# A change to a kernel

A Trainium2 kernel in raw Bass. Each change is traced through the code before it is run; then its result is given, and at the end why.

## The inputs

From the reference program:

~~~python
kernel_name = 'mk_adj_resnorm_d4_adj_r2_ae16e1'
~~~

The reference program's inputs, by name, type and shape:

~~~text
x: float32 [16, 512, 128]
adj: float32 [512, 512]
L0_gnn_alpha_train: float32 [512]
L0_gnn_w: float32 [128, 128]
L0_gnn_d: float32 [128]
L0_gnn_fc_in_w: float32 [128, 128]
L0_gnn_fc_in_b: float32 [128]
L1_gnn_W1: float32 [256, 128]
L1_gnn_b1: float32 [256]
L1_gnn_g1: float32 [256]
L1_gnn_be1: float32 [256]
L1_gnn_W2: float32 [128, 256]
L1_gnn_b2: float32 [128]
L1_gnn_g2: float32 [128]
L1_gnn_be2: float32 [128]
L2_gnn_W: float32 [128, 384]
L3_gnn_W: float32 [128, 128]
L3_gnn_a: float32 [256, 1]
~~~

## The kernel

This version passes the check below. Parts that the changes do not touch are left out, as marked.

~~~python
from contextlib import ExitStack
from math import factorial
import concourse.bass as bass
from concourse import mybir
F32 = mybir.dt.float32
F32R = mybir.dt.float32r
BF16 = mybir.dt.bfloat16
ALU = mybir.AluOpType
ACT = mybir.ActivationFunctionType
AX = mybir.AxisListType
P = 128
B, N, D = 16, 512, 128
NT = N // P
STEPS = 8
DT = 1.0 / STEPS
BABY = 3
H, HD = 4, D // 4
CH = 256 // P
EPS = 1e-5
MASKED = -1.0e30
CREDIT = 2
SLOPE = 0.2
def after(b, per, k=None):
    return (b + CREDIT) * per + (per if k is None else k)
def hold(eng, gate):
    eng.sem_inc(gate, 1)
def flat(ap):
    return ap.rearrange("p a b -> p (a b)")
# ... lines 29 to 34 left out
def setup_constants(nc, ctx, m, ins, bank):
    def sb(name, shape, dt=F32):
        return ctx.enter_context(nc.sbuf_tensor(name, shape, dt))
    m.X = sb("X", [P, B, NT, D])
    m.ident = sb("ident", [P, P])
    m.identb = sb("identb", [P, P], BF16)
    m.neg_half = sb("neg_half", [P, 16])
    m.mask_ij = sb("mask_ij", [P, NT, N], BF16)
    m.mask_ji = sb("mask_ji", [P, NT, N], BF16)
# ... lines 44 to 60 left out
def batch_flat(X, b):
    return X[:, bass.ds(b, 1)].rearrange("p a t d -> p (a t d)")
class Norm:
    def __init__(self, nc, ctx, m, name):
        self.m = m
        self.stats = [ctx.enter_context(nc.sbuf_tensor(f"{name}_stats{k}", [P, 4, 6], F32)) for k in range(2)]
# ... lines 67 to 70 left out
        self.gate = ctx.enter_context(nc.semaphore(f"{name}_gate"))
        self.s_stats, self.s_aggr, self.s_eps, self.s_rstd, self.s_x = (
            ctx.enter_context(nc.semaphore(f"{name}_{x}")) for x in ("stats", "aggr", "eps", "rstd", "x"))
# ... lines 74 to 122 left out
def layer0(nc, m, ins, bank, L1):
    GB = 2
    groups = B // GB
    with ExitStack() as own:
        def sb(name, shape, dt=F32):
            return own.enter_context(nc.sbuf_tensor(name, shape, dt))
        sems = []
        def sem(name):
            sems.append(nc.alloc_semaphore("l0_" + name))
            return sems[-1]
# ... lines 133 to 141 left out
        G = [sb(f"G{k}", [P, BABY, NT, GB * D]) for k in range(2)]
# ... lines 143 to 168 left out
        junk = in_G("junk", [P, N])
# ... lines 170 to 175 left out
        col = sb("col", [P, 5, NT])
        coef = sb("coef", [P, 9])
        Y = sb("Y", [P, 2, NT])
# ... lines 179 to 209 left out
        gate = sem("gate")
        x_st = [sem(f"x_staged{k}") for k in range(GB)]
        x_hi = sem("x_high")
        x_lo = sem("x_low")
# ... lines 214 to 265 left out
        def _(sp):
# ... lines 267 to 305 left out
        def _(act):
# ... lines 307 to 332 left out
            def step(s, par, alive, nth):
                for what, k in order_of(s, "ACT"):
# ... lines 335 to 387 left out
                    elif what == "#v":
                        act.wait_ge(wa_c, 3)
                        for n, f in enumerate((1.0, 1.0 / (1.0 - SLOPE))):
                            act.activation(m.wB[n][:], m.WX[:, D + n:D + n + 1].broadcast_to([P, P]), ACT.Copy,
                                           scale=f).then_inc(wb_c, 1)
# ... lines 393 to 423 left out
        def _(pool):
# ... lines 425 to 468 left out
        def _(dve):
# ... lines 470 to 514 left out
            def step(s, par, alive, nth):
                for what, k in order_of(s, "DVE"):
# ... lines 517 to 595 left out
                    elif what == "#Y":
                        dve.wait_ge(t_Yr, 1)
                        for t in range(NT):
                            dve.wait_ge(v_Y2, t)
                            dve.tensor_tensor_reduce(out=dY[:].rearrange("p t d -> p (t d)"), in0=psum_y[2][:], in1=L[:, t],
                                                     scale=1.0, scalar=0.0, op0=ALU.mult, op1=ALU.add,
# ... lines 602 to 638 left out
                    elif what == "#w":
# ... lines 640 to 647 left out
                        dve.tensor_copy(L1.W3T[:], bank[3][:, 0:D]).then_inc(wt_c, 1)
                    elif what == "#v":
                        dve.wait_ge(wa_ps, 1)
                        for n, (col, f) in enumerate(((0, 1.0), (1, 1.0 - SLOPE), (1, SLOPE))):
                            dve.tensor_scalar(m.WX[:, D + n:D + n + 1], bank[3][:, col:col + 1], f, None, ALU.mult).then_inc(wa_c, 1)
                    elif what == "#D":
                        dve.wait_ge(t_AT, NT)
                        dve.wait_ge(v_mij, 1)
                        for t in range(NT):
                            s_ = slice(t * P, t * P + P)
                            dve.tensor_tensor(A[:, t, s_], A[:, t, s_], m.ident[:], ALU.add).then_inc(v_As, 1)
# ... lines 659 to 682 left out
        def _(pe):
# ... lines 684 to 700 left out
            pe.transpose(bank[7][:, 0:D], w_sb[:], m.ident[:]).then_inc(t_wT, 1)
# ... lines 702 to 706 left out
            def step(s, par, alive, nth):
                for what, k in order_of(s, "PE"):
                    if what in STAGE and not alive[STAGE[what]]:
                        continue
                    if what == "y":
# ... lines 712 to 718 left out
                        else:
                            pe.wait_ge(x_lo, after(b, 1))
# ... lines 721 to 755 left out
                    elif what == "#R":
                        n = RV_FIRST[k - 1]
                        pe.wait_ge(v_R, 9 - n)
                        pe.matmul(bank[7][:, 0:(8 - n) * D], RV[:, n], flat(RV[:, n:8]), start=True, stop=True).then_inc(t_R, 1)
                    elif what == "#Q":
                        pe.wait_ge(v_R, 9)
                        pe.wait_ge(fc_in, 16)
                        for n, (rv, out) in enumerate(Q_BANKS):
                            pe.matmul(out, fc[:], flat(rv), start=True, stop=True).then_inc(t_Q, 1)
                    elif what == "#C":
                        pe.wait_ge(c_bB, 1)
                        for n, (rv, out) in enumerate(C_BANKS):
                            pe.wait_ge(c_Q, n + 1)
                            pe.matmul(out, bB[:], flat(rv), start=True, stop=True).then_inc(t_cB, 1)
# ... lines 770 to 788 left out
                    elif what == "#w":
                        pe.wait_ge(la_w_in, 2 * 16)
                        pe.wait_ge(g_sb, after(B - 1, NT))
                        for n, w in enumerate((L1.w1, L1.w2)):
                            for c in range(CH):
                                pe.transpose(bank[4][:, (n * CH + c) * P:(n * CH + c + 1) * P], w[:, c],
                                             m.ident[:]).then_inc(la_w_ps, 1)
                        pe.wait_ge(w3_in, 2 * 16)
                        pe.transpose(bank[3][:, 0:D], m.WX[:, 0:D], m.ident[:]).then_inc(wt_ps, 1)
                    elif what == "#v":
                        pe.wait_ge(wt_c, 1)
                        pe.matmul(bank[3][:, 0:2], L1.W3T[:], L1.a3[:], start=True, stop=True).then_inc(wa_ps, 1)
# ... lines 801 to 834 left out
class Layer1:
    def __init__(self, nc, m):
        self.first = nc.sbuf_base
        self.at = nc.sbuf_base
        def at(name, shape, dt=F32):
# ... lines 840 to 849 left out
        self.st1 = at("st1", [P, CH, B, 6])
        self.st2 = at("st2", [P, 1, B, 6])
# ... lines 852 to 856 left out
        self.w1 = at("w1", [P, CH, D])
# ... lines 858 to 861 left out
        self.at = 170304
# ... lines 863 to 865 left out
        self.at = 221952
# ... lines 867 to 872 left out
def layer1_rest(nc, ctx, m, bank, L1):
    with ExitStack() as own:
        own.enter_context(nc.sbuf_tensor("layer1_kept", [P, (L1.kept - L1.first) // 4], F32))
# ... lines 876 to 878 left out
def batch_norm_affine(nc, m, name, st, par, aff, channels):
    with ExitStack() as own:
# ... lines 881 to 888 left out
        def _(dve):
# ... lines 890 to 898 left out
        def _(pool):
            pool.wait_ge(agg, channels)
            pool.tensor_scalar(ve[:], mv[:, :, 1], EPS, 1.0, ALU.add, ALU.mult).then_inc(root, 1)
            pool.wait_ge(root, 1)
            pool.tensor_tensor(ve[:], ve[:], m.neg_half[:, 0:channels], ALU.pow).then_inc(root, 1)
def layer1_second(nc, m, bank, W2T, par2, Hb, aff1, O, st2):
    with ExitStack() as own:
        hf = [own.enter_context(nc.sbuf_tensor(f"hf{k}", [P, CH, N], F32)) for k in range(2)]
        relu = own.enter_context(nc.semaphore("relu"))
        o_ps, o_sb, o_st = (own.enter_context(nc.semaphore(f"o_{x}")) for x in ("in_psum", "out", "stats"))
        block = own.enter_context(nc.Block())
        @block.scalar
        def _(act):
            act.sem_inc(relu, CREDIT * CH)
            def step(s, par, alive, nth):
                act.wait_ge(o_ps, after(s - 2, 1))
                for c in range(CH):
                    act.activation(hf[par][:, c], Hb[:, c, bass.ds(s, 1)].rearrange("p a n -> p (a n)"), ACT.Relu,
                                   scale=aff1[:, 0, c:c + 1], bias=aff1[:, 1, c:c + 1]).then_inc(relu, 1)
            pairs(act, B, 1, step)
        @block.vector
        def _(dve):
            dve.sem_inc(o_sb, CREDIT)
            def step(s, par, alive, nth):
                if alive[0]:
                    dve.wait_ge(o_ps, after(s, 1))
                    dve.tensor_scalar(O[:, bass.ds(s, 1)].rearrange("p a n -> p (a n)"), bank[par][:],
                                      par2[:, 0, 0:1], None, ALU.add).then_inc(o_sb, 1)
# ... lines 927 to 933 left out
        def _(pe):
            pe.sem_inc(o_ps, CREDIT)
            def step(s, par, alive, nth):
# ... lines 937 to 940 left out
                last.then_inc(o_ps, 1)
            pairs(pe, B, 1, step)
def staged(text):
    return [(word.split(":")[0], int(word.split(":")[1])) for word in text.split()]
def layer3(nc, own, m, bank, out, rl1_at, ready):
    at = [172352]
    def sb(name, shape, dt=F32):
        return own.enter_context(nc.sbuf_tensor(name, shape, dt))
# ... lines 949 to 955 left out
    def sem(name):
        return own.enter_context(nc.semaphore("c_" + name))
# ... lines 958 to 962 left out
    junk = [over(f"junk3{k}", [P, N], BF16) for k in range(2)]
# ... lines 964 to 967 left out
    mx = [over(f"mx3{k}", [P, NT]) for k in range(2)]
    em = [over(f"em{k}", [P, 2, NT]) for k in range(2)]
    rec = [over(f"rec3{k}", [P, NT]) for k in range(2)]
    at[0] = 205120
# ... lines 972 to 974 left out
    S1, S2_REST, S2_SLOPE = D + 1, D + 2, D + 3
    const = sem("const")
    x_f = sem("x_copied")
    x_ps = sem("x_turned"); x_c = sem("xT_out"); x_hi = sem("xT_high")
    wh_ps = sem("Wh_in_psum"); wh_c = sem("Wh_out")
    s2_ps = sem("s2_rows"); s1_ps = sem("s1_rows")
    s_mx = sem("row_max")
# ... lines 982 to 986 left out
    rcp = sem("reciprocal")
# ... lines 988 to 990 left out
    gate = sem("gate")
    LAST = B - 1
    out_bank = [bank[6], bank[7]]
    PE_ORDER = staged("w0:1 q2:2 w1:1 q3:2 a3:3 i:1 x:0 a0:2 j:0 a1:2 q0:1 q1:1 a2:2")
    ACT_ORDER = staged("L3:2 E0:2 W0:1 W1:1 E1:2 XR:0 G:1 L0:1 L1:1 X:0 L2:1")
    DVE_ORDER = staged("m0:0 m1:0 d0:2 e0:1 e1:1 r0:2 m2:0 e2:1 e3:1 m3:0 r1:2 d1:2 c0:0 c1:0 r2:2 r3:2 b:2 B:2")
# ... lines 997 to 1013 left out
    def sync(sp):
# ... lines 1015 to 1027 left out
        for k in range(2):
            sp.wait_ge(stored[k], 16 + 16 * (B // 2))
# ... lines 1030 to 1034 left out
    def pool_constants(pool):
        pool.sem_inc(x_f, CREDIT)
# ... lines 1037 to 1041 left out
    def pool_copy(pool, s, par, first=False):
        pool.wait_ge(x_ps, after(s - 2, 1))
        pool.wait_ge(ready["X"], after(s, 4))
# ... lines 1045 to 1047 left out
        pool.tensor_copy(flat(Xf[par][:]), batch_flat(m.X, s)).then_inc(x_f, 1)
    def pool_last_root(pool):
        rstd, aggr = norm.rstd[1], norm.aggr[1]
        pool.wait_ge(norm.s_x, after(LAST - 2, 4))
        for h in range(2):
# ... lines 1053 to 1055 left out
            pool.tensor_scalar(rstd[:, two], aggr[:, two, 1], EPS, 1.0, ALU.add, ALU.mult).then_inc(last_eps, 1)
            pool.wait_ge(last_eps, h + 1)
            pool.tensor_tensor(rstd[:, two], rstd[:, two], m.neg_half[:, 0:2], ALU.pow).then_inc(last_rstd, 1)
    def pool_norm(pool, b, par, copied):
        pool.wait_ge(x_f, after(copied, 1))
# ... lines 1061 to 1072 left out
        pairs(pool, B, 4, step, first=4)
    def act_credits(act):
        act.sem_inc(x_c, CREDIT)
        act.sem_inc(x_hi, CREDIT)
# ... lines 1077 to 1080 left out
    def act_items(act):
        def item(name, b, par, nth):
            what, k = name[0], int(name[1]) if name[-1].isdigit() else 0
            if name == "XR":
                act.wait_ge(x_ps, after(b, 1))
                act.wait_ge(s2_ps, after(b - 1, 1))
                act.copy(xTr[:], x_bank(b)[:]).then_inc(x_hi, 1)
            elif what == "X":
                act.wait_ge(x_ps, after(b, 1))
                act.wait_ge(s1_ps, after(b - 2, 1))
                act.wait_ge(wh_ps, after(b - 2, 2))
                act.copy(xT[par][:], x_bank(b)[:]).then_inc(x_c, 1)
# ... lines 1093 to 1104 left out
            elif what == "G":
                act.wait_ge(e_m, after(b, 2))
                act.wait_ge(r_ps, after(b - 2, NT))
                for t in range(NT):
                    act.activation(dg[par][:, t], m.identb[:], ACT.Copy,
                                   scale=em[par][:, 1, t:t + 1]).then_inc(d_g, 1)
# ... lines 1111 to 1115 left out
    def act_last(act, item):
        item("L3", LAST, 1, LAST // 2)
        item("E0", LAST, 1, LAST // 2)
# ... lines 1119 to 1122 left out
    def dve_credits(dve):
        dve.sem_inc(s_mx, CREDIT * NT)
        dve.sem_inc(e_m, CREDIT * 2)
        dve.sem_inc(e_s, CREDIT * NT)
        dve.sem_inc(rcp, CREDIT * 2)
        dve.sem_inc(res, CREDIT * NT)
        norm.credit_dve(dve)
    def dve_items(dve):
        def item(name, b, par, nth):
            what, k = name[0], int(name[1]) if name[-1].isdigit() else 0
            if what == "m":
                dve.wait_ge(s2_ps, after(b, 1))
                dve.wait_ge(s_mx, after(b, NT, k - 1))
                hold(dve, gate)
                dve.tensor_tensor_reduce(out=junk[k % 2][:], in0=s2_bank(b)[:], in1=m.mask_ij[:, k],
                                         scale=1.0, scalar=3.0 * MASKED, op0=ALU.add, op1=ALU.max,
                                         accum_out=mx[par][:, k:k + 1]).then_inc(s_mx, 1)
            elif what == "e":
# ... lines 1141 to 1144 left out
                dve.scalar_tensor_tensor(out=pr[par][:, k], in0=bank[4 + k % 2][:],
                                         scalar=Wh[par][:, k, S2_SLOPE:S2_SLOPE + 1], in1=rl[par][:, k],
                                         op0=ALU.add, op1=ALU.add).then_inc(e_s, 1)
            elif name == "c0":
                dve.wait_ge(s_mx, after(b, NT))
                dve.wait_ge(wh_c, after(b, 2))
                dve.scalar_tensor_tensor(out=em[par][:, 0], in0=Wh[par][:, :, S1], scalar=SLOPE - 1.0, in1=mx[par][:],
                                         op0=ALU.mult, op1=ALU.subtract).then_inc(e_m, 1)
            elif name == "c1":
                dve.wait_ge(e_m, after(b, 2, 1))
                dve.wait_ge(d_g, after(b - 2, NT))
                dve.scalar_tensor_tensor(out=em[par][:, 1], in0=mx[par][:], scalar=-SLOPE, in1=em[par][:, 0],
                                         op0=ALU.mult, op1=ALU.min).then_inc(e_m, 1)
            elif what == "d":
                dve.wait_ge(av, after(b, NT, 2 * k + 2))
                dve.wait_ge(res, after(b - 2, NT))
                dve.reciprocal(rec[par][:, 2 * k:2 * k + 2],
                               out_bank[k][:, 0:2 * (D + 2)].rearrange("p (t d) -> p t d", t=2)[:, :, 0]
                               ).then_inc(rcp, 1)
            elif what == "r":
                h, t = divmod(k, 2)
                if t == 0:
                    dve.wait_ge(rcp, after(b, 2, h + 1))
                    dve.wait_ge(stored[par], (nth + 1) * 16)
                dve.scalar_tensor_tensor(out=r[par][:, k], in0=out_bank[h][:, t * (D + 2) + 1:t * (D + 2) + D + 1],
                                         scalar=rec[par][:, k:k + 1], in1=tile_of(m.X, b, k),
                                         op0=ALU.mult, op1=ALU.add).then_inc(res, 1)
# ... lines 1172 to 1174 left out
            elif what == "B":
                norm.aggregate(dve, b + CREDIT, par)
        return item
    def dve_last(dve, item):
        for h in range(2):
            for name in (f"d{h}", f"r{2 * h}", f"r{2 * h + 1}"):
                item(name, LAST, 1, LAST // 2)
# ... lines 1182 to 1185 left out
            hold(dve, gate)
# ... lines 1187 to 1189 left out
        for h in range(2):
            dve.wait_ge(last_rstd, h + 1)
            hold(dve, gate)
# ... lines 1193 to 1195 left out
    def pe_credits(pe):
        for s in (x_ps, s2_ps, s1_ps):
# ... lines 1198 to 1201 left out
    def pe_items(pe):
        def item(name, b, par, nth):
            what, k = name[0], int(name[1]) if name[-1].isdigit() else 0
            if what == "x":
                pe.wait_ge(x_f, after(b, 1))
                if is_batch(b, 0):
                    pe.wait_ge(*ready["score banks"])
                if is_batch(b, 1):
                    pe.wait_ge(*ready["second wide"])
                pe.wait_ge(wh_c, after(b - 1, 2))
                for t in range(NT):
                    last = pe.transpose(x_bank(b)[:, t * P:t * P + P], Xf[par][:, t], m.ident[:])
                last.then_inc(x_ps, 1)
            elif what == "w":
                pe.wait_ge(x_c, after(b, 1))
                pe.wait_ge(x_hi, after(b, 1))
                if is_batch(b, 0) and k == 1:
                    pe.wait_ge(s_mx, after(0, NT))
                if is_batch(b, 1) and k == 0:
                    pe.wait_ge(*ready["second wide"])
# ... lines 1222 to 1226 left out
            elif what == "j":
                pe.wait_ge(x_hi, after(b, 1))
                pe.wait_ge(s_mx, after(b - 1, NT))
                if is_batch(b, 1):
                    pe.wait_ge(*ready["second wide"])
                pe.matmul(s2_bank(b)[:], wB[1][:], xTr[:], start=True, stop=True).then_inc(s2_ps, 1)
            elif what == "i":
# ... lines 1234 to 1236 left out
                if is_batch(b, 1):
                    pe.wait_ge(*ready["second wide"])
                pe.matmul(s1_bank(b)[:], wB[0][:], xT[par][:], start=True, stop=True).then_inc(s1_ps, 1)
            elif what == "a":
                h, t = divmod(k, 2)
                one_by_one = isinstance(b, int) and b == LAST
                pe.wait_ge(ex, after(b, 2, 1 if one_by_one else 2))
                pe.wait_ge(res, after(b - 1, NT, 2 * h + 2))
                if is_batch(b, 0):
                    for done in ready["ring"]:
# ... lines 1247 to 1254 left out
            elif what == "q":
# ... lines 1256 to 1261 left out
                pe.matmul(bank[4 + k % 2][:], m.identb[:], m.mask_ji[:, k], start=True, stop=False)
                pe.matmul(bank[4 + k % 2][:], onesb[:], flat(dg[par][:]), start=False, stop=True).then_inc(r_ps, 1)
        return item
# ... lines 1265 to 1269 left out
    third.pe_order, third.act_order, third.dve_order = PE_ORDER, ACT_ORDER, DVE_ORDER
    return third
def layers2_3(nc, m, bank, wide, out):
    SCALE = float(HD) ** -0.5
    TILES = H * NT
    EXPS = H * 2
    with ExitStack() as own:
        def sb(name, shape, dt=F32):
            return own.enter_context(nc.sbuf_tensor(name, shape, dt))
        def sem(name):
            return own.enter_context(nc.semaphore(name))
        W, Wr, ones, qk_st, mask_q = m.W2, m.Wr, m.ones_hd, m.qk_st, m.mask_q
        Xf = [sb(f"Xb{k}", [P, NT, D]) for k in range(2)]
        xT = [sb(f"xT{k}", [P, N]) for k in range(2)]
        xTr = [sb(f"xT_{h}", [P, N], F32R) for h in ("hi", "lo")]
        qkT_at = nc.sbuf_base
        qkT = [sb(f"qkT{k}", [P, 4, N], F32R) for k in range(2)]
        Q_LO, Q_HI, K_HI, K_LO = range(4)
        q_st, k_st = qk_st[:, 0], qk_st[:, 1]
# ... lines 1289 to 1295 stand in the diff
                [sb(f"prob1{h}", [P, NT, N]) for h in range(2)] + late]
        half_sum = [sb(f"half_sum{h}", [P, 2, N]) for h in range(H)]
        oT = sb("oT", [P, N])
        denT = sb("denT", [P, N])
        rec = sb("rec", [P, NT, H, 1])
        r = sb("rb", [P, NT, D])
        on = sb("on", [P, N])
        norm1 = Norm(nc, own, m, "n1")
        norm = Norm(nc, own, m, "n2")
        bn = sem("bn_applied"); b_ps = sem("bn_turned"); res1 = sem("residual1")
        x_f = sem("x_in_place")
        x_ps = sem("x_turned"); x_hi = sem("xT_high"); x_c = sem("xT_out"); x_lo = sem("xT_low")
        q_ps = sem("q_in_psum"); q_hi = sem("q_high"); q_lo = sem("q_low")
        k_ps = sem("k_in_psum"); k_hi = sem("k_high"); k_lo = sem("k_low")
# ... lines 1310 to 1317 stand in the diff
        o_c = sem("outT_out"); d_c = sem("denominatorT_out")
        o_ps = sem("out_turned"); d_ps = sem("denominator_turned")
        rcp = sem("reciprocal"); o_n = sem("out_divided"); o_r = sem("residual")
        gate = sem("gate")
        STACKED = 3 * 16
        third = layer3(nc, own, m, bank, out, qkT_at,
                       {"O": (bn, after(B - 1, 1)), "X": norm.s_x, "score banks": (s_mx, after(B - 1, TILES)),
# ... lines 1325 to 1343 stand in the diff
                for name, back in items:
                    if alive[back]:
                        act_on(name, s - back, (par + back) % 2, s, alive)
            pairs(eng, B, depth, step, last=last)
        def tail(text, items, second, third_item):
            backs = dict(items)
            for word in text.split():
                name, b = word.split(".")
                b = int(b)
                if name[0] == "3":
# ... lines 1354 to 1360 stand in the diff
                sp.sem_inc(row_in[h], CREDIT * 16)
                sp.sem_inc(stacked[h], CREDIT * STACKED)
            def transfer(name, b, bp, s, alive):
                h = int(name[2])
# ... lines 1365 to 1374 stand in the diff
                    sp.wait_ge(k_lo, after(b, 1))
                    hold(sp, gate)
                    for g, (q, k) in enumerate(((Q_HI, K_HI), (Q_HI, K_LO), (Q_LO, K_HI))):
                        sp.dma_start(qk_st[g * HD:(g + 1) * HD, :, h].bitcast(F32),
                                     qkT[bp][h * HD:(h + 1) * HD, q:k + 1:k - q].bitcast(F32)).then_inc(stacked[h], 16)
            run(sp, SP_ORDER, transfer)
# ... lines 1381 to 1387 stand in the diff
                n.credit_pool(pool)
            def work(name, b, bp, s, alive):
                if name == "g1":
                    norm1.root_and_shift(pool, b + CREDIT, bp)
                elif name == "g2":
                    norm.root_and_shift(pool, b + CREDIT, bp)
                elif name == "X":
                    pool.wait_ge(norm1.s_x, after(b, 4))
                    hold(pool, gate)
                    pool.tensor_copy(batch_flat(m.X, b), flat(Xf[bp][:])).then_inc(x_f, 1)
                elif name == "xl":
                    pool.wait_ge(x_c, after(b, 1))
                    pool.wait_ge(k_ps, after(b - 1, 1))
                    pool.tensor_tensor(xTr[1][:], xT[bp][:], xTr[0][:].bitcast(F32), ALU.subtract).then_inc(x_lo, 1)
                elif name[0] == "S":
                    h = int(name[1])
                    pool.wait_ge(t_exp, after(b, EXPS, 2 * h + 2))
# ... lines 1405 to 1430 stand in the diff
                n.credit_apply(act)
            def projections_free(b):
                for h in range(H):
                    act.wait_ge(stacked[h], after(b - 2, STACKED))
                act.wait_ge(s_ps, after(b - 2, TILES))
            def work(name, b, bp, s, alive):
                if name == "N":
                    act.wait_ge(b_ps, after(b - 1, 1))
                    hold(act, gate)
                    act.activation(on[:], m.O[:, bass.ds(b, 1)].rearrange("p a n -> p (a n)"), ACT.Identity,
                                   scale=m.aff2[:, 0, 0:1], bias=m.aff2[:, 1, 0:1]).then_inc(bn, 1)
                elif name == "Y":
                    norm1.apply_act(act, b + CREDIT, bp, Xf[bp], lambda k: Xf[bp][:, k])
                elif name == "y":
                    norm.apply_act(act, b + CREDIT, bp, r, lambda k: tile_of(m.X, b, k))
                elif name == "xh":
                    act.wait_ge(x_ps, after(b, 1))
                    act.wait_ge(k_ps, after(b - 1, 1))
                    act.copy(xTr[0][:], ring["x"][:]).then_inc(x_hi, 1)
                elif name == "xc":
                    act.wait_ge(x_ps, after(b, 1))
                    act.wait_ge(v_ps, after(b - 2, 1))
                    act.copy(xT[bp][:], ring["x"][:]).then_inc(x_c, 1)
                elif name == "qh":
                    projections_free(b)
                    act.wait_ge(q_ps, after(b, 1))
                    act.copy(qkT[bp][:, Q_HI], ring["q"][:]).then_inc(q_hi, 1)
                elif name == "kh":
                    projections_free(b)
                    act.wait_ge(k_ps, after(b, 1))
                    act.copy(qkT[bp][:, K_HI], ring["k"][:]).then_inc(k_hi, 1)
                elif name == "vc":
                    act.wait_ge(v_ps, after(b, 1))
                    act.wait_ge(av, after(b - 2, NT))
                    act.copy(flat(v[bp][:]), ring["v"][:]).then_inc(v_c, 1)
                elif name[0] == "E":
                    k = int(name[1])
                    h, half = divmod(k, 2)
                    act.wait_ge(t_ps, after(b, H, h + 1))
                    if k == 0:
                        act.wait_ge(av, after(b - 2, NT))
                        act.wait_ge(h_sum, after(b - 2, H))
                    if k == 4:
                        act.wait_ge(av, after(b - 1, NT))
# ... lines 1475 to 1486 stand in the diff
                    act.copy(denT[:], ring["D0"][:]).then_inc(d_c, 1)
                elif name == "f":
# ... lines 1489 to 1504 stand in the diff
            norm.credit_dve(dve)
            def work(name, b, bp, s, alive):
                if name == "R":
                    dve.wait_ge(b_ps, after(b, 1))
                    dve.wait_ge(x_ps, after(b - 2, 1))
                    dve.wait_ge(x_f, after(b - 2, 1))
                    hold(dve, gate)
                    dve.tensor_tensor(flat(Xf[bp][:]), ring["T"][:], batch_flat(m.X, b), ALU.add).then_inc(res1, 1)
                elif name == "B":
                    dve.wait_ge(res1, after(b, 1))
                    norm1.statistics(dve, b + CREDIT, bp, Xf[bp])
                    norm1.aggregate(dve, b + CREDIT, bp)
                elif name == "ql":
                    dve.wait_ge(q_hi, after(b, 1))
                    dve.tensor_tensor(qkT[bp][:, Q_LO], ring["q"][:], qkT[bp][:, Q_HI].bitcast(F32),
                                      ALU.subtract).then_inc(q_lo, 1)
                elif name == "kl":
                    dve.wait_ge(k_hi, after(b, 1))
# ... lines 1523 to 1539 stand in the diff
                    dve.wait_ge(d_ps, after(b, 1))
                    dve.wait_ge(o_n, after(b - 1, 1))
                    dve.reciprocal(rec[:, :, :, 0],
                                   ring["d"][:].rearrange("p (t h d) -> p t h d", h=H, d=HD)[:, :, :, 0]
                                   ).then_inc(rcp, 1)
                elif name == "c2":
                    dve.wait_ge(o_ps, after(b, 1))
                    dve.wait_ge(rcp, after(b, 1))
                    dve.wait_ge(norm.s_x, after(b - 1, 4))
# ... lines 1549 to 1568 stand in the diff
            pe.sem_inc(dn, CREDIT * 2)
            pe.sem_inc(av, CREDIT * NT)
            def wait_for_bank(s, alive, item):
                was = [True] * len(alive) if not isinstance(s, int) else [0 <= s - 1 - k < B for k in range(len(alive))]
                turns = [(s - 1, was, i) for i in RING] + [(s, alive, i) for i in RING]
                at = [name for name, _ in RING].index(item)
                for then, live, (name, back) in turns[at + len(RING) - 1::-1]:
# ... lines 1576 to 1586 stand in the diff
                    wait_for_bank(s, alive, name)
                if name == "T":
                    pe.wait_ge(bn, after(b, 1))
                    for t in range(NT):
                        last = pe.transpose(out[:, t * P:t * P + P], on[:, t * P:t * P + P], m.ident[:])
                    last.then_inc(b_ps, 1)
                elif name == "x":
                    pe.wait_ge(norm1.s_x, after(b, 4))
                    for t in range(NT):
                        last = pe.transpose(out[:, t * P:t * P + P], Xf[bp][:, t], m.ident[:])
                    last.then_inc(x_ps, 1)
                elif name == "q":
                    pe.wait_ge(x_lo, after(b, 1))
                    three_pass(pe, out[:], [h[:, 0:D] for h in Wr], [h[:] for h in xTr]).then_inc(q_ps, 1)
                elif name == "k":
                    pe.wait_ge(x_lo, after(b, 1))
                    three_pass(pe, out[:], [h[:, D:2 * D] for h in Wr], [h[:] for h in xTr]).then_inc(k_ps, 1)
                elif name == "v":
                    pe.wait_ge(x_c, after(b, 1))
                    for t in range(NT):
                        last = pe.matmul(out[:, t * P:t * P + P], xT[bp][:, t * P:t * P + P], W[:, 2 * D:],
# ... lines 1608 to 1634 stand in the diff
                            q = slice(32 * j, 32 * j + 32)
                            last = pe.matmul(bank[j][32 * c:32 * c + 32, :], m.identb[q, q], mask_q[q, c],
                                             start=False, stop=True, skip_group_check=True)
                    last.then_inc(t_ps, 1)
                elif name[0] == "D":
                    k = int(name[1])
                    if k == 0:
                        pe.wait_ge(h_sum, after(b, H))
                    for h in range(H):
                        last = pe.matmul(ring["D0"][h * HD:(h + 1) * HD, :], ones[:], half_sum[h][:, k],
                                         start=(k == 0), stop=(k == 1), skip_group_check=True)
                    last.then_inc(dn, 1)
                elif name[0] == "V":
                    k = int(name[1])
                    if k == 0:
                        pe.wait_ge(v_c, after(b, 1))
                        pe.wait_ge(t_exp, after(b, EXPS))
                    for h in range(H):
                        c = slice(h * HD, (h + 1) * HD)
                        last = pe.matmul(ring["V0"][c, :], v[bp][:, k, c], prob[bp][h][:, k],
                                         start=(k == 0), stop=(k == NT - 1), skip_group_check=True)
                    last.then_inc(av, 1)
                elif name == "o":
                    pe.wait_ge(o_c, after(b, 1))
                    for t in range(NT):
                        last = pe.transpose(out[:, t * P:t * P + P], oT[:, t * P:t * P + P], m.ident[:])
                    last.then_inc(o_ps, 1)
                elif name == "d":
                    pe.wait_ge(d_c, after(b, 1))
# ... lines 1664 to 1675 stand in the diff
        wide = [ctx.enter_context(nc.psum_tensor(f"wide{k}", [P, 1024], F32)) for k in range(2)]
        bank = [w[:, k * 512:k * 512 + 512] for w in wide for k in range(2)]
        bank += [ctx.enter_context(nc.psum_tensor(f"bank{k}", [P, 512], F32))[:] for k in range(4, 8)]
        m = Memory()
        setup_constants(nc, ctx, m, ins, bank)
        L1 = Layer1(nc, m)
        layer0(nc, m, ins, bank, L1)
        with ExitStack() as second:
            layer1_rest(nc, second, m, bank, L1)
            layers2_3(nc, m, bank, wide, out)
_INS = ["x", "adj", "L0_gnn_alpha_train", "L0_gnn_w", "L0_gnn_d", "L0_gnn_fc_in_w", "L0_gnn_fc_in_b",
        "L1_gnn_W1", "L1_gnn_b1", "L1_gnn_g1", "L1_gnn_be1", "L1_gnn_W2", "L1_gnn_b2", "L1_gnn_g2", "L1_gnn_be2",
        "L2_gnn_W", "L3_gnn_W", "L3_gnn_a"]
def kernel(**inputs):
    import numpy as _np
    import concourse.bacc as _bacc
# ... lines 1692 to 1694 left out
    for name in _INS:
        a = _np.ascontiguousarray(inputs[name])
        arrays[f"in_{name}_dram"] = a
        ins[name] = nc.dram_tensor(f"in_{name}_dram", a.shape, mybir.dt.from_np(a.dtype), kind="ExternalInput").ap()
    out = nc.dram_tensor("out_0_dram", (B, N, D), F32, kind="ExternalOutput").ap()
# ... lines 1700 to 1702 left out
~~~

## The check

Each version is built for the chip and then run in the instruction-level simulator with its race detector on. The run must end, and the outputs must be finite and agree with the reference within bounds. A version can fail by a data race, a semaphore race, a deadlock, NaN or inf, wrong values, a read of memory that it has not written, or a refusal by the build. The simulator fills memory that was never written with NaN and refuses most reads of bytes that still belong to an earlier tile.

## Change 1, to the kernel above

~~~diff
--- before.py
+++ after.py
@@ -1289,7 +1289,7 @@
         v = [sb(f"v{k}", [P, NT, D]) for k in range(2)]
         junk = [sb(f"junk{k}", [P, N], BF16) for k in range(2)]
         mx = [sb(f"mx{k}", [P, TILES]) for k in range(2)]
-        neg_row = [sb(f"neg_row{k}", [2 * NT, P], F32R) for k in range(2)]
+        neg_row = sb("neg_row", [TILES, P], F32R)
         late = [sb(f"prob{h}", [P, NT, N]) for h in (2, 3)]
         prob = [[nc.alloc_sbuf_tensor_at(f"prob0{h}", [P, NT, N], F32, offset=m.ah_at + h * NT * N * 4)
                  for h in range(2)] + late,
@@ -1310,8 +1310,7 @@
         v_ps = sem("v_in_psum"); v_c = sem("v_out")
         stacked = [sem(f"stacked{h}") for h in range(H)]
         s_ps = sem("scores"); s_mx = sem("row_max")
-        n_ps = [sem(f"max_turned{p}") for p in range(2)]
-        n_row = [sem(f"neg_row_out{p}") for p in range(2)]
+        n_ps = sem("max_turned"); n_row = sem("neg_row_out")
         row_in = [sem(f"row_in{h}") for h in range(H)]
         t_ps = sem("scores_t"); t_exp = sem("exp_done"); h_sum = sem("half_sums")
         dn = sem("denominators"); av = sem("values")
@@ -1325,19 +1324,25 @@
                         "second wide": (t_exp, after(B - 1, EXPS)),
                         "ring": ((rcp, after(B - 1, 1)), (o_n, after(B - 1, 1)))})
         block = own.enter_context(nc.Block())
-        PE_ORDER = staged("t0:3 s0:2 m:3 D0:4 D1:4 V0:4 V1:4 s1:2 t1:3 s2:2 V2:4 V3:4 s3:2 x:1 t2:3 s4:2 n:2 d:4 o:4 "
-                          "s5:2 T:0 q:1 t3:3 s6:2 k:1 v:2 s7:2")
-        ACT_ORDER = staged("kh:2 E0:3 mr:3 N:0 E1:3 Y:1 e:4 E2:3 E3:3 y:5 f:4 xh:1 xc:1 nr:2 E4:3 E5:3 qh:1 E6:3 E7:3 vc:2")
-        DVE_ORDER = staged("u5:2 R:0 ql:1 u6:2 u7:2 kl:1 B:0 u0:1 b:4 u1:1 u2:1 u3:1 u4:1 c1:3 c2:3")
-        POOL_ORDER = staged("xl:1 r:4 S2:3 X:1 S3:3 g1:0 g2:4 S0:2 S1:2")
-        SP_ORDER = staged("st3:1 dn1:0 st0:0 dn0:0 st1:0 dn3:0 dn2:0 st2:0")
-        RING = [(name, back) for name, back in PE_ORDER if name in ("T", "x", "q", "k", "v", "n", "m", "D0", "V0", "d", "o")]
-        ring = {name: bank[6 + n % 2] for n, (name, _) in enumerate(RING)}
+        PE_ORDER = staged("v:4 k:3 t2:5 D0:6 D1:6 s0:3 x:2 n:4 t3:5 d:6 T:0 s1:3 o:6 t0:4 V0:5 V1:5 s2:3 q:2 t1:4 V2:5 V3:5 s3:3")
+        ACT_ORDER = staged("E0:5 E1:5 Y:2 qh:3 E2:5 E3:5 f:6 vc:4 kh:3 N:0 E4:5 E5:5 e:6 xc:2 nr:4 E6:5 E7:5 y:7 xh:2")
+        DVE_ORDER = staged("ql:3 b:7 u3:4 kl:3 u0:3 R:0 c1:6 u1:3 B:0 c2:6 u2:3 r:6")
+        POOL_ORDER = staged("X:2 g2:7 S0:5 S1:5 xl:2 S2:5 S3:5 g1:0")
+        SP_ORDER = staged("dn2:1 st3:1 st0:0 st1:0 dn3:1 dn0:0 st2:0 dn1:0")
+        ring = {name: bank[6 + k] for name, k in staged("T:1 x:1 k:0 v:1 q:0 n:0 D0:1 V0:0 d:0 o:1")}
+        RING = [item for item in PE_ORDER if item[0] in ring]
+        ROWS = [bank[0], bank[1], bank[4], bank[5]]
+        SHARED = 2
         def released(name, b):
             return {"x": (x_c, after(b, 1)), "q": (q_lo, after(b, 1)), "k": (k_lo, after(b, 1)),
-                    "v": (v_c, after(b, 1)), "n": (n_row[0], after(b, 1)), "m": (n_row[1], after(b, 1)),
-                    "D0": (d_c, after(b, 1)), "V0": (o_c, after(b, 1)), "d": (rcp, after(b, 1)),
-                    "o": (o_n, after(b, 1)), "T": (res1, after(b, 1))}[name]
+                    "v": (v_c, after(b, 1)), "n": (n_row, after(b, 1)), "D0": (d_c, after(b, 1)),
+                    "V0": (o_c, after(b, 1)), "d": (rcp, after(b, 1)), "o": (o_n, after(b, 1)),
+                    "T": (res1, after(b, 1))}[name]
+        def before(name, b, kind):
+            names = [n for n, _ in PE_ORDER]
+            at = names.index(name)
+            k = max(range(len(names)), key=lambda k: (names[k][0] == kind, (k - at - 1) % len(names)))
+            return int(names[k][1]), b + dict(PE_ORDER)[name] - PE_ORDER[k][1] - (k > at)
         def run(eng, items, act_on, last=None):
             depth = 1 + max(back for _, back in items)
             def step(s, par, alive, nth):
@@ -1354,7 +1359,7 @@
                     third_item(name[1:], b, b % 2, b // 2)
                 else:
                     s = b + backs[name]
-                    second(name, b, b % 2, s, [0 <= s - k < B for k in range(6)])
+                    second(name, b, b % 2, s, [0 <= s - k < B for k in range(8)])
         @block.sync
         def _(sp):
             for h in range(H):
@@ -1365,10 +1370,10 @@
                 sp.wait_ge(t_ps, after(b - 1, H, h + 1))
                 hold(sp, gate)
                 if name[0] == "d":
-                    sp.wait_ge(n_row[h // 2], after(b, 1))
+                    sp.wait_ge(n_row, after(b, 1))
                     hold(sp, gate)
                     sp.dma_start(q_st[3 * HD:3 * HD + 1, h].bitcast(F32).rearrange("a (t p) -> a t p", p=P),
-                                 neg_row[h // 2][h % 2 * NT:h % 2 * NT + NT].bitcast(F32)).then_inc(row_in[h], 16)
+                                 neg_row[h * NT:h * NT + NT].bitcast(F32)).then_inc(row_in[h], 16)
                 else:
                     sp.wait_ge(q_lo, after(b, 1))
                     hold(sp, gate)
@@ -1381,7 +1386,7 @@
             third.sync(sp)
         @block.gpsimd
         def _(pool):
-            for s in (x_f, x_lo, o_r):
+            for s in (x_f, x_lo):
                 pool.sem_inc(s, CREDIT)
             pool.sem_inc(h_sum, CREDIT * H)
             for n in (norm1, norm):
@@ -1405,26 +1410,21 @@
                     pool.wait_ge(dn, after(b - 1, 2))
                     pool.tensor_tensor(flat(half_sum[h][:]), flat(prob[bp][h][:, 0:2]), flat(prob[bp][h][:, 2:4]),
                                        ALU.add).then_inc(h_sum, 1)
-                elif name == "r":
-                    pool.wait_ge(o_n, after(b, 1))
-                    pool.wait_ge(x_f, after(b, 1))
-                    hold(pool, gate)
-                    pool.tensor_tensor(flat(r[:]), flat(r[:]), batch_flat(m.X, b), ALU.add).then_inc(o_r, 1)
-            run(pool, POOL_ORDER, work, last=16)
+            run(pool, POOL_ORDER, work, last=18)
             third.pool_constants(pool)
             third.pool_copy(pool, 0, 0, first=True)
-            tail("S2.14 S3.14 r.13 g2.13 S0.15 S1.15", POOL_ORDER, work, None)
+            tail("g2.12 S0.14 S1.14 S2.14 S3.14", POOL_ORDER, work, None)
             third.pool_copy(pool, 1, 1, first=True)
-            tail("S2.15 r.14 S3.15 g2.14", POOL_ORDER, work, None)
+            tail("g2.13 S0.15 S1.15 S2.15 S3.15 g2.14", POOL_ORDER, work, None)
             third.pool_copy(pool, 2, 0, first=True)
             third.pool_copy(pool, 3, 1, first=True)
-            tail("r.15 g2.15", POOL_ORDER, work, None)
+            tail("g2.15", POOL_ORDER, work, None)
             third.pool_norm(pool, 0, 0, 3)
             third.pool_rest(pool)
         @block.scalar
         def _(act):
             third.act_credits(act)
-            for s in (bn, x_hi, x_c, q_hi, k_hi, v_c, n_row[0], n_row[1], o_c, d_c):
+            for s in (bn, x_hi, x_c, q_hi, k_hi, v_c, n_row, o_c, d_c):
                 act.sem_inc(s, CREDIT)
             act.sem_inc(t_exp, CREDIT * EXPS)
             for n in (norm1, norm):
@@ -1475,12 +1475,11 @@
                         act.wait_ge(h_sum, after(b - 1, H))
                     act.activation(flat(prob[bp][h][:, 2 * half:2 * half + 2]), wide[half][:], ACT.Exp,
                                    scale=SCALE).then_inc(t_exp, 1)
-                elif name in ("nr", "mr"):
-                    p = "nm".index(name[0])
-                    act.wait_ge(n_ps[p], after(b, 1))
-                    for h in (2 * p, 2 * p + 1):
+                elif name == "nr":
+                    act.wait_ge(n_ps, after(b, 1))
+                    for h in range(H):
                         act.wait_ge(row_in[h], after(b - 1, 16))
-                    act.activation(neg_row[p][:], ring[name[0]][0:2 * NT, 0:P], ACT.Copy, scale=-1.0).then_inc(n_row[p], 1)
+                    act.activation(neg_row[:], ring["n"][0:TILES, 0:P], ACT.Copy, scale=-1.0).then_inc(n_row, 1)
                 elif name == "e":
                     act.wait_ge(dn, after(b, 2))
                     act.wait_ge(d_ps, after(b - 1, 1))
@@ -1489,16 +1488,17 @@
                     act.wait_ge(av, after(b, NT))
                     act.wait_ge(o_ps, after(b - 1, 1))
                     act.copy(oT[:], ring["V0"][:]).then_inc(o_c, 1)
-            run(act, ACT_ORDER, work, last=17)
+            run(act, ACT_ORDER, work, last=18)
             item = third.act_items(act)
-            tail("E0.15 3XR.0 mr.15 E1.15 3X.0 e.14 E2.15 E3.15 y.13 f.14 E4.15 E5.15 3W0.0 3W1.0 E6.15 E7.15 3XR.1 3G.0 3L0.0 "
-                 "3L1.0 3X.1 3L2.0 e.15 3L3.0 y.14 3E0.0 f.15 3W0.1 3W1.1 3E1.0 3XR.2 3G.1 3L0.1 3L1.1 3X.2 3L2.1 y.15", ACT_ORDER, work, item)
+            tail("E0.14 E1.14 E2.14 E3.14 f.13 vc.15 E4.14 E5.14 e.13 nr.15 E6.14 E7.14 3XR.0 3X.0 y.12 E0.15 E1.15 3W0.0 "
+                 "E2.15 E3.15 f.14 3W1.0 E4.15 E5.15 e.14 E6.15 E7.15 3G.0 3L0.0 3L1.0 y.13 3XR.1 3L2.0 3L3.0 3X.1 f.15 e.15 "
+                 "3E0.0 3W0.1 3W1.1 y.14 3E1.0 3XR.2 3G.1 3L0.1 3L1.1 3X.2 3L2.1 y.15", ACT_ORDER, work, item)
             pairs(act, B, 4, third.in_order(item, third.act_order), last=B, first=3)
             third.act_last(act, item)
         @block.vector
         def _(dve):
             third.dve_credits(dve)
-            for s in (res1, q_lo, k_lo, rcp, o_n):
+            for s in (res1, q_lo, k_lo, rcp, o_n, o_r):
                 dve.sem_inc(s, CREDIT)
             dve.sem_inc(s_mx, CREDIT * TILES)
             norm1.credit_dve(dve)
@@ -1523,17 +1523,16 @@
                     dve.tensor_tensor(qkT[bp][:, K_LO], ring["k"][:], qkT[bp][:, K_HI].bitcast(F32),
                                       ALU.subtract).then_inc(k_lo, 1)
                 elif name[0] == "u":
-                    k = int(name[1])
-                    pair, i = divmod(k, NT)
-                    for hh in range(2):
-                        tile = 2 * k + hh
-                        col = (2 * pair + hh) * NT + i
+                    i = int(name[1])
+                    for h in range(H):
+                        tile = i * H + h
+                        col = h * NT + i
                         dve.wait_ge(s_ps, after(b, TILES, tile + 1))
                         dve.wait_ge(s_mx, after(b, TILES, tile - 1))
                         if tile == 0:
-                            dve.wait_ge(n_ps[1], after(b - 2, 1))
+                            dve.wait_ge(n_ps, after(b - 2, 1))
                         hold(dve, gate)
-                        dve.tensor_tensor_reduce(out=junk[hh][:], in0=bank[4 + hh][:], in1=m.mask_ij[:, i],
+                        dve.tensor_tensor_reduce(out=junk[h % 2][:], in0=ROWS[h][:], in1=m.mask_ij[:, i],
                                                  scale=1.0, scalar=3.0 * MASKED, op0=ALU.add, op1=ALU.max,
                                                  accum_out=mx[bp][:, col:col + 1]).then_inc(s_mx, 1)
                 elif name == "c1":
@@ -1549,20 +1548,25 @@
                     dve.tensor_tensor(r[:].rearrange("p t (h d) -> p t h d", h=H),
                                       ring["o"][:].rearrange("p (t h d) -> p t h d", h=H, d=HD),
                                       rec[:].broadcast_to([P, NT, H, HD]), ALU.mult).then_inc(o_n, 1)
+                elif name == "r":
+                    dve.wait_ge(o_n, after(b, 1))
+                    dve.wait_ge(x_f, after(b, 1))
+                    hold(dve, gate)
+                    dve.tensor_tensor(flat(r[:]), flat(r[:]), batch_flat(m.X, b), ALU.add).then_inc(o_r, 1)
                 elif name == "b":
                     dve.wait_ge(o_r, after(b, 1))
                     norm.statistics(dve, b + CREDIT, bp, r)
                     norm.aggregate(dve, b + CREDIT, bp)
-            run(dve, DVE_ORDER, work, last=16)
+            run(dve, DVE_ORDER, work, last=18)
             item = third.dve_items(dve)
-            tail("u5.15 u6.15 u7.15 b.13 3m0.0 3m1.0 3m2.0 3m3.0 c1.14 c2.14 3c0.0 3c1.0 3m0.1 3m1.1 b.14 3e0.0 3e1.0 3m2.1 3e2.0 "
-                 "3e3.0 c1.15 c2.15 3m3.1 3c0.1 3c1.1 b.15", DVE_ORDER, work, item)
+            tail("b.12 u3.15 c1.13 c2.13 r.13 3m0.0 3m1.0 3m2.0 3m3.0 b.13 3c0.0 3c1.0 c1.14 c2.14 r.14 b.14 3e0.0 3e1.0 "
+                 "3m0.1 3m1.1 3e2.0 3e3.0 c1.15 c2.15 r.15 3m2.1 3m3.1 3c0.1 3c1.1 b.15", DVE_ORDER, work, item)
             pairs(dve, B, 3, third.in_order(item, third.dve_order), last=B, first=2)
             third.dve_last(dve, item)
         @block.tensor
         def _(pe):
             third.pe_credits(pe)
-            for s in (b_ps, x_ps, q_ps, k_ps, v_ps, n_ps[0], n_ps[1], o_ps, d_ps):
+            for s in (b_ps, x_ps, q_ps, k_ps, v_ps, n_ps, o_ps, d_ps):
                 pe.sem_inc(s, CREDIT)
             pe.sem_inc(s_ps, CREDIT * TILES)
             pe.sem_inc(t_ps, CREDIT * H)
@@ -1576,11 +1580,11 @@
                     if live[back] and ring[name] is ring[item]:
                         pe.wait_ge(*released(name, then - back))
                         return
-            SPARE = {("T", 0): 14, ("x", 1): 3, ("k", 1): 2, ("s0", 2): 5, ("s1", 2): 3, ("s2", 2): 3, ("s3", 2): 2, ("s4", 2): 2}
+            SPARE = {("T", 0): 12, ("T", 1): 5, ("x", 2): 3, ("q", 2): 3, ("k", 3): 2, ("s0", 3): 4, ("s1", 3): 3, ("s2", 3): 3}
             def work(name, b, bp, s, alive):
                 product(name, b, bp, s, alive)
-                for _ in range(SPARE.get((name, s), 0) if isinstance(s, int) and s < 3 else 0):
-                    pe.matmul(bank[0][:], m.identb[:], m.mask_ji[:, 0], start=True, stop=True)
+                for _ in range(SPARE.get((name, s), 0) if isinstance(s, int) and s < 4 else 0):
+                    pe.matmul(bank[2][:], m.identb[:], m.mask_ji[:, 0], start=True, stop=True)
             def product(name, b, bp, s, alive):
                 out = ring.get(name)
                 if out is not None:
@@ -1608,27 +1612,32 @@
                                          start=True, stop=True)
                     last.then_inc(v_ps, 1)
                 elif name[0] == "s":
-                    k = int(name[1])
-                    pair, i = divmod(k, NT)
-                    if k == 0:
+                    i = int(name[1])
+                    if i == 0:
                         pe.wait_ge(q_hi, after(b, 1))
                         pe.wait_ge(k_hi, after(b, 1))
-                    for hh in range(2):
-                        pe.wait_ge(s_mx, after(b, TILES, 2 * k + hh - 1))
-                        c = slice((2 * pair + hh) * HD, (2 * pair + hh + 1) * HD)
-                        pe.matmul(bank[4 + hh][:], qkT[bp][c, Q_HI, i * P:i * P + P], qkT[bp][c, K_HI],
+                    pe.wait_ge(s_mx, after(b, TILES, i * H))
+                    h, bt = before(name, b, "t")
+                    if not isinstance(bt, int) or bt >= 0:
+                        pe.wait_ge(t_exp, after(bt, EXPS, 2 * h + 1))
+                    for h in range(H):
+                        c = slice(h * HD, h * HD + HD)
+                        pe.matmul(ROWS[h][:], qkT[bp][c, Q_HI, i * P:i * P + P], qkT[bp][c, K_HI],
                                   start=True, stop=True).then_inc(s_ps, 1)
-                elif name in ("n", "m"):
-                    p = "nm".index(name)
-                    pe.wait_ge(s_mx, after(b, TILES, (p + 1) * TILES // 2))
-                    pe.transpose(out[0:2 * NT, 0:P], mx[bp][:, 2 * NT * p:2 * NT * (p + 1)], m.ident[:]).then_inc(n_ps[p], 1)
+                elif name == "n":
+                    pe.wait_ge(s_mx, after(b, TILES))
+                    pe.transpose(out[0:TILES, 0:P], mx[bp][:], m.ident[:]).then_inc(n_ps, 1)
                 elif name[0] == "t":
                     k = int(name[1])
                     pe.wait_ge(row_in[k], after(b, 16))
                     pe.wait_ge(stacked[k], after(b, STACKED))
-                    for j in range(NT):
-                        if j % 2 == 0:
-                            pe.wait_ge(t_exp, after(b, EXPS, 2 * k - 1 + j // 2))
+                    pe.wait_ge(t_exp, after(b, EXPS, 2 * k))
+                    i, bs = before(name, b, "s")
+                    if isinstance(bs, int) and bs >= B:
+                        i, bs = NT - 1, B - 1
+                    for j in (2, 3, 0, 1):
+                        if j < SHARED:
+                            pe.wait_ge(s_mx, after(bs, TILES, i * H + j + 1))
                         pe.matmul(bank[j][:], k_st[:, k, j * P:j * P + P], q_st[:, k], start=True, stop=True)
                     for c in range(4):
                         for j in range(NT):
@@ -1664,12 +1673,12 @@
                     for t in range(NT):
                         last = pe.transpose(out[:, t * P:t * P + P], denT[:, t * P:t * P + P], m.ident[:])
                     last.then_inc(d_ps, 1)
-            run(pe, PE_ORDER, work, last=17)
+            run(pe, PE_ORDER, work, last=18)
             item = third.pe_items(pe)
             pe.wait_ge(third.const, 3)
-            tail("t0.15 m.15 3x.0 D0.14 D1.14 V0.14 t1.15 V1.14 3j.0 V2.14 V3.14 t2.15 d.14 o.14 3w0.0 3w1.0 t3.15 3i.0 3x.1 3j.1 "
-                 "D0.15 D1.15 V0.15 V1.15 V2.15 3q0.0 3q1.0 V3.15 3w0.1 3q2.0 3w1.1 3q3.0 d.15 o.15 3i.1 3x.2 3a0.0 3j.2 3a1.0 "
-                 "3q0.1 3q1.1 3a2.0", PE_ORDER, work, item)
+            tail("v.15 t2.14 D0.13 D1.13 n.15 t3.14 3x.0 d.13 o.13 t0.15 3j.0 V0.14 V1.14 t1.15 3w0.0 V2.14 V3.14 3w1.0 t2.15 "
+                 "D0.14 D1.14 3i.0 t3.15 d.14 o.14 V0.15 V1.15 3x.1 V2.15 V3.15 3j.1 D0.15 D1.15 3q0.0 3q1.0 d.15 3w0.1 3q2.0 "
+                 "3w1.1 3q3.0 o.15 3i.1 3x.2 3a0.0 3j.2 3a1.0 3q0.1 3q1.1 3a2.0", PE_ORDER, work, item)
             pairs(pe, B, 4, third.in_order(item, third.pe_order), first=3)
 def build(nc, ins, out):
     with ExitStack() as ctx:
~~~

### Trace

1. The hunks, in order.
   - `neg_row`: two [8, P] tiles become one [16, P] tile.
   - `n_ps`/`n_row`: pairs become single semaphores.
   - New PE, ACT, DVE, POOL and SP orders. `ring` has an explicit bank map on banks 6 and 7. `ROWS` = banks 0, 1, 4, 5. `released` loses `m`; `before` is new.
   - Tail alive list: 6 entries become 8.
   - SP: the `neg_row` slice is `h*NT`.
   - Pool: `r` moves to DVE, with the `o_r` credit. Tails and `last` change.
   - ACT: one `nr`; tails change.
   - DVE: `u` does four heads per row block; `r` is added.
   - PE: spare matmuls go to bank 2; `s`, `n` and `t` change their waits, and `s` its banks; tails change.

2. Row maxima. `mx[bp]` is [P, 16] and `col = h * NT + i` covers 0 to 15. The transpose writes `out[0:16, 0:P]`, and ACT copies 16 rows to `neg_row`. SP takes rows 4h to 4h+3. `nr` waits for all four `row_in` of b-1 before it overwrites the single tile. The two tiles took 512 bytes a partition each and one remains, so space shrinks. This closes.

3. Banks 0 and 1 are now shared by `s` and `t`. Is each side held?
   - For `s0` of b, `before` finds the nearest earlier `t`, which is `t2:5`, giving (2, b+3-5) = (2, b-2). The wait is `after(b-2, EXPS, 5)`, which is E4, the half-0 reader of banks 0 and 1 for head 2.
   - For `t0` of b, the nearest `s` is `s1:3`, giving batch b+1. The waits for j = 0, 1 are `i * H + j + 1` = 5 and 6, the maxima read from banks 0 and 1.
   - For `t2` of b, the nearest `s` wraps to `s3`. The batch is b+5-3-1 = b+1, and the counts are 13 and 14.
   - Banks 2 and 3 are held by `after(b, EXPS, 2 * k)`.
   - In the tail, `bs >= B` falls back to the last row of batch 15.

   The waits match the readers.

4. Score rows. `s` waits for `s_mx` at `i*H`, so all four earlier reductions are done before banks 0, 1, 4 and 5 are rewritten. For i = 0 it needs u3 of b-1, which DVE runs as `u3:4` in the same step. PE meets `s0:3` there, and of PE's items `u3` itself waits only for the `s3` of the step before. No cycle shows.

5. Residual on DVE. `r` waits for `o_n(b)` and `x_f(b)`, adds `batch_flat(m.X, b)` and increments `o_r`, which is credited 2 on DVE. `b` waits for `o_r(b)`. All operands are SBUF. This closes.

6. The order of the x copies on ACT. The old order was `xh:1 xc:1`, adjacent, with `xh` first. The new order ends `... e:6 xc:2 nr:4 E6:5 E7:5 y:7 xh:2`, so `xc` precedes `xh`. The bodies are unchanged: `xc` writes `xT[bp]` and raises `x_c`; `xh` runs `act.copy(xTr[0][:], ring["x"][:])` and raises `x_hi`. Who relies on `x_c` to mean that both copies are done?

7. Pool `xl` waits for `x_c(b)` and `k_ps(b-1)`, then computes `xT[bp] - xTr[0]`. In the old order ACT's strict FIFO put `xh` before the increment of `x_c`. Now the increment comes before `xh` starts.
   - First trip, step 2, b = 0: `xc` waits for `x_ps` at `after(0, 1)` = 3 and `v_ps` at `after(-2, 1)` = 1, a credit. `x_c` then goes from 2 to 3.
   - Pool's wait for `x_c` >= 3 passes, and `k_ps(-1)` = 2 is a credit. `xl` reads `xTr[0]`.
   - ACT's items between the two are dead at step 2 (`nr` needs batch -2), so `xh` of batch 0 starts writing `xTr[0]` at about the same time. No wait joins them.

8. Middle trip, step 8, b = 6: between `xc` and `xh` ACT runs `nr` of 4, `E6` and `E7` of 3 and `y` of 1. Pool's `xl` sits after `S1:5`, which needs only four exponentials and `dn` of the batch before. Pool can therefore read `xTr[0]` with batch 5's contents while `xh` of 6 is still to come. The `k_ps` wait orders `xh` after old readers on PE only, not against Pool. PE `q` waits for `x_lo` alone, so it too reads `xTr[0]` without an order after `xh`.

9. The same reversal at PSUM. `released("x")` is `x_c`. In `PE_ORDER` the next user of bank 7 after `x:2` is `T:0`, since `n` and `d` are on bank 6. At step 2, `T` of batch 2 waits for `bn`, raised by `N`, which stands before `xc` on ACT, and for `x_c(0)` = 3. It then transposes into bank 7. `xh` of batch 0 reads bank 7 after `xc`. Nothing orders this TensorE write against that ScalarE read. The Trainium skill's PSUM page states that two engines in one bank and quadrant at once raise a collision, and all four quadrants are touched here.

10. Could a printed wait close either place? The waits of `xl`, `q`, `T` and the table `released` are printed, and none names `x_hi`. The last printed increment before the reader is `x_c`. The two pairs stay open on every step.

11. Weighing. The shared score banks, single `neg_row` and moved residual hold. The reversed `xh`/`xc` leaves `xTr[0]` (ACT write, Pool and PE reads) and bank 7 (ACT read, PE write) unordered from batch 0 on. Unwritten bytes or wrong values could follow, but the unordered access is present on every schedule and likely comes first. The forecast is a data race reported at the first x copies.

Verdict before the run: it fails with a data race (chance of passing: 4 in 100).

### Result

The version failed with a data race.

~~~text
PsumBankConflict: PSUM bank conflict (core 0): PE WRITE(bank7) and the earlier Activation READ(bank7) both use PSUM bank 7, partitions 0-31, and nothing orders them: the earlier instruction is Activation instruction #279 and engine PE is only synchronized with Activation instructions through #278.
Prior Instruction I-4893 : ACT TensorCopy wait:S[k_in_psum]>=2 out=[dt.float32r@xT_hi_set:[[512, 128], [1, 512]]] in=[dt.float32@bank7_set:[[512, 128], [1, 512]]]  update:S[xT_high]++1
Current Instruction I-7666 :  PE Matmult wait:S[bn_applied]>=5 out=[dt.float32@bank7_set:[[512, 128], [1, 128]]] in=[dt.float32@ident_set:[[128, 128], [1, 128]], dt.float32@on_set:[[512, 128], [1, 128]]] start_tensor_calc=True stop_tensor_calc=True is_transpose=True tile_size=(128, 128) tile_position=(0, 0) 
~~~

## Trying a fix

Step 9 holds: Activation #279 is `xh`, raising `xT_high` after reading bank 7; PE's `T` transpose (`bn_applied` >= 5) knows only #278, `xc`. Steps 7 and 8 share the reversal, so let `xh` lead. Separately, `q:2` stands inside V0 to V3 on bank 6: map it to bank 7.

~~~diff
--- before.py
+++ after.py
@@ -1326,9 +1326,9 @@
         block = own.enter_context(nc.Block())
         PE_ORDER = staged("v:4 k:3 t2:5 D0:6 D1:6 s0:3 x:2 n:4 t3:5 d:6 T:0 s1:3 o:6 t0:4 V0:5 V1:5 s2:3 q:2 t1:4 V2:5 V3:5 s3:3")
-        ACT_ORDER = staged("E0:5 E1:5 Y:2 qh:3 E2:5 E3:5 f:6 vc:4 kh:3 N:0 E4:5 E5:5 e:6 xc:2 nr:4 E6:5 E7:5 y:7 xh:2")
+        ACT_ORDER = staged("E0:5 E1:5 Y:2 qh:3 E2:5 E3:5 f:6 vc:4 kh:3 N:0 E4:5 E5:5 e:6 xh:2 xc:2 nr:4 E6:5 E7:5 y:7")
         DVE_ORDER = staged("ql:3 b:7 u3:4 kl:3 u0:3 R:0 c1:6 u1:3 B:0 c2:6 u2:3 r:6")
         POOL_ORDER = staged("X:2 g2:7 S0:5 S1:5 xl:2 S2:5 S3:5 g1:0")
         SP_ORDER = staged("dn2:1 st3:1 st0:0 st1:0 dn3:1 dn0:0 st2:0 dn1:0")
-        ring = {name: bank[6 + k] for name, k in staged("T:1 x:1 k:0 v:1 q:0 n:0 D0:1 V0:0 d:0 o:1")}
+        ring = {name: bank[6 + k] for name, k in staged("T:1 x:1 k:0 v:1 q:1 n:0 D0:1 V0:0 d:0 o:1")}
         RING = [item for item in PE_ORDER if item[0] in ring]
         ROWS = [bank[0], bank[1], bank[4], bank[5]]
~~~

With `xh` first, `x_c` again covers both copies for `xl` and `T`; its `k_ps(b-1)` wait is met by `k:3`, ahead of `x:2`. On bank 6, `q` at step 5 would await `o_c(0)`, which needs V3 behind it: a deadlock. On bank 7 it follows `o` and awaits `o_n`; `v` awaits `q_lo`, raised after early `qh`. No cycle shows. The long tails and left-out lines remain the risk. Chance of passing: 68 in 100.

The patched version passed the check.

The pass confirms that nothing unordered or stuck is left in the simulator; the patched version was not run on a chip. The order edit cures the race and gives up only the placing of `xh` last. The move of `q` to bank 7 was not tested alone, so the deadlock at step 5 is traced, not proven. That #278 is `xc` is likely; the message does not name it. The lines left out were not traced.

## Why change 1 failed

Accesses by two engines to one PSUM bank and quadrant must be ordered; the message and the PSUM page give this rule. The earlier kernel was protected by `xh:1 xc:1`: ScalarE is strict FIFO, so the later `x_c` implied both reads.

The second rule, traced but not run alone: an item whose matmuls use `start=True` must not take an accumulation's bank and quadrants between its first and last matmul. Where the item's wait needs the last matmul, as with `q` and `o_c`, PE deadlocks.

A chip is exposed too: the skill page gives `PSUM_COLLISION` and wrong data on overlap, and the transpose may overwrite what `xh` still has to read.

The trace in hindsight. The forecast was right. Step 9 decided it: it named the reported pair on bank 7. Steps 6 and 7 found the companion fault on `xTr[0]`; the patched version does not have it. The message does not test that pair.

Step 8 is false in "orders `xh` after old readers on PE only, not against Pool": `k` of b-1 waits for `x_lo` of b-1, so Pool's old read is ordered as well. The open Pool reader is `xl` of b. "PE `q` waits for `x_lo` alone" is false too: `wait_for_bank` adds the release of the bank's last live user, which from step 5 on is `o_c`. By that trace PE would stop at step 5 and never reach the step 8 that the trace walks. Before step 5 the added wait does not cover `xh` of the same batch, but `o_c`, raised behind that `xh` on ACT, would; the fault that step 8 names on `xTr[0]` stands for Pool's `xl`. Step 10's "open on every step" is too wide: `x:2` is first live at step 2.

Step 1 listed the explicit bank map, but no later step walked `q` against `V0` on bank 6, so the likely deadlock was missed.

To carry over. When a static order swaps two copies from one PSUM bank on a FIFO engine, check that each release of the bank covers the copy that is now last, and that each consumer's wait covers the copy that it reads. When banks are reassigned as well, walk each accumulation from its first to its last matmul for another item on the same bank.
